# Start-up rework: router weights and gates packed into one load, router and validity sums moved into the warm-up, first loads re-paced

A Trainium2 kernel in raw Bass, reviewed for correctness before it was run.

## The reference

~~~python
import numpy as np
import jax
import jax.numpy as jnp
def _softmax(x, axis=-1):
    return jax.nn.softmax(x, axis=axis)
def _gelu(x):
    return jax.nn.gelu(x, approximate=True)
def _silu(x):
    return jax.nn.silu(x)
def _sigmoid(x):
    return jax.nn.sigmoid(x)
def _layernorm(x, axis=-1, eps=1e-05):
    m = jnp.mean(x, axis=axis, keepdims=True)
    v = jnp.var(x, axis=axis, keepdims=True)
    return (x - m) / jnp.sqrt(v + eps)
def _scatter_add(tgt, idx, src, axis=0):
    return tgt.at[idx].add(src)
def _segment_sum(src, seg, n):
    return jax.ops.segment_sum(src, seg, n)
kernel_name = 'mk_flamingo_gated_d1_seqx_r4_30bc59'
def setup_inputs(seed: int=0):
    np.random.seed(seed)
    _w = jnp.asarray
    def _rec_inputs():
        import jax
        import jax.numpy as jnp
        _rk = jax.random.key(seed)
        x = -0.000125 + 0.9999 * jax.random.normal(jax.random.fold_in(_rk, 1), (32, 112, 512), jnp.float32)
        _lenS = 112 - jax.random.randint(jax.random.fold_in(_rk, 7), (32,), 0, max(1, 112 // 4) + 1, jnp.int32)
        _lenS2 = 375 - jax.random.randint(jax.random.fold_in(_rk, 8), (32,), 0, max(1, 375 // 4) + 1, jnp.int32)
        _ctx_2048P = jax.random.normal(jax.random.fold_in(_rk, 11), (32, 16, 512), jnp.float32)
        _ctx_2048c = jax.random.dirichlet(jax.random.fold_in(_rk, 511), 0.3 * jnp.ones((16,), jnp.float32), (32, 375))
        _ctx_2048t = jnp.einsum('bsk,bkd->bsd', _ctx_2048c, _ctx_2048P)
        _ctx_2048t = _ctx_2048t * jax.lax.rsqrt(jnp.mean(jnp.square(_ctx_2048t)) + 1e-12) * 0.953939
        ctx_2048 = -0.000514642 + 1.00011 * (_ctx_2048t + 0.3 * jax.random.normal(jax.random.fold_in(_rk, 611), (32, 375, 512), jnp.float32))
        _validS = jnp.arange(112)[None, :] < _lenS[:, None]
        _validS2 = jnp.arange(375)[None, :] < _lenS2[:, None]
        _causal = jnp.tril(jnp.ones((112, 112), dtype=bool))
        mask_BxS2_bk0 = jnp.logical_not(jnp.broadcast_to(_validS2[:, :], (32, 375)))
        _g = jax.random.normal(jax.random.fold_in(_rk, 9001), (2, 1), jnp.float32)
        _g = jnp.sign(_g) * jnp.maximum(jnp.abs(_g), 1.0) + (_g == 0) * 1.0
        g_xattn = _g[0]
        g_ffn = _g[1]
        return (x, ctx_2048, mask_BxS2_bk0, g_xattn, g_ffn)
    x, ctx_2048, mask_BxS2_bk0, g_xattn, g_ffn = _rec_inputs()
    def _L0_xattn_setup():
        import jax, jax.numpy as jnp
        import numpy as np
        key = jax.random.key(seed)
        k1, k2, k3 = jax.random.split(key, 3)
        B, S, D, M = (8, 512, 512, 128)
        hidden_states = jax.random.normal(k1, (B, S, D), dtype=jnp.float32)
        memory_tokens = jax.random.normal(k2, (B, M, D), dtype=jnp.float32)
        memory_mask = jax.random.randint(k3, (B, M), 0, 2).astype(jnp.bool_)
        return {'hidden_states': hidden_states, 'memory_tokens': memory_tokens, 'memory_mask': memory_mask}
    _L0_xattn_all = _L0_xattn_setup()
    _L0_xattn_in = {k: v for k, v in _L0_xattn_all.items() if k in ()}
    del _L0_xattn_all
    def _L0_ffn_setup():
        import jax, jax.numpy as jnp
        import numpy as np
        B, S, H, E = (4, 512, 512, 8)
        key = jax.random.key(seed)
        k1, k2, k3 = jax.random.split(key, 3)
        x = jax.random.normal(k1, (B, S, H), dtype=jnp.float32)
        Wg = jax.random.normal(k2, (H, E), dtype=jnp.float32) * 0.02
        W = jax.random.normal(k3, (E, H, H), dtype=jnp.float32) * 0.02
        b = jnp.zeros((E, H), dtype=jnp.float32)
        return {'x': x, 'Wg': Wg, 'W': W, 'b': b}
    _L0_ffn_all = _L0_ffn_setup()
    _L0_ffn_in = {k: v for k, v in _L0_ffn_all.items() if k in ('Wg', 'W', 'b')}
    del _L0_ffn_all
    return {'x': x, 'ctx_2048': ctx_2048, 'mask_BxS2_bk0': mask_BxS2_bk0, 'g_xattn': g_xattn, 'g_ffn': g_ffn, 'L0_ffn_Wg': _L0_ffn_in['Wg'], 'L0_ffn_W': _L0_ffn_in['W'], 'L0_ffn_b': _L0_ffn_in['b']}
def reference(x, ctx_2048, mask_BxS2_bk0, g_xattn, g_ffn, L0_ffn_Wg, L0_ffn_W, L0_ffn_b):
    import jax
    import jax.numpy as jnp
    def _L0_xattn_ref(hidden_states, memory_tokens, memory_mask):
        import jax, jax.numpy as jnp
        import numpy as np
        B, S, D = hidden_states.shape
        scale = 1.0 / jnp.sqrt(jnp.asarray(D, hidden_states.dtype))
        scores = jnp.einsum('bsd,bmd->bsm', hidden_states, memory_tokens) * scale
        neg_inf = jnp.asarray(-1e+30, scores.dtype)
        scores = jnp.where(memory_mask[:, None, :], scores, neg_inf)
        attn = jax.nn.softmax(scores, axis=-1)
        readout = jnp.einsum('bsm,bmd->bsd', attn, memory_tokens)
        valid_b = jnp.any(memory_mask, axis=-1)
        out = jnp.where(valid_b[:, None, None], readout, jnp.zeros_like(readout))
        return out
    def _L0_ffn_ref(x, Wg, W, b):
        import jax, jax.numpy as jnp
        import numpy as np
        B, S, H, E = (4, 512, 512, 8)
        logits = jnp.einsum('bsh,he->bse', x, Wg)
        probs = jax.nn.softmax(logits, axis=-1)
        idx = jnp.argmax(probs, axis=-1)
        onehot = jax.nn.one_hot(idx, E, dtype=x.dtype)
        combine = onehot * probs
        y = jnp.einsum('bsh,ehd->bsed', x, W) + b
        out = jnp.einsum('bsed,bse->bsd', y, combine)
        return out
    x = x + jnp.tanh(g_xattn[0]) * _L0_xattn_ref(_layernorm(x, axis=-1), ctx_2048, mask_BxS2_bk0)
    x = x + jnp.tanh(g_ffn[0]) * _L0_ffn_ref(_layernorm(x, axis=-1), L0_ffn_Wg, L0_ffn_W, L0_ffn_b)
    return x
_drawn_inputs = setup_inputs
def setup_inputs(seed=0):
    import zlib
    import numpy as np
    out = dict(_drawn_inputs(seed))
    spreads = {'L0_ffn_b': (0.0, 0.409)}
    factors = {}
    for name, (base, spread) in spreads.items():
        noise = np.random.default_rng([zlib.crc32(name.encode()), seed]).standard_normal(out[name].shape)
        drawn = base * np.exp(spread * noise) if base else spread * noise
        out[name] = jnp.asarray(drawn.astype(out[name].dtype))
    for name, factor in factors.items():
        out[name] = (out[name] * factor).astype(out[name].dtype)
    return out
~~~

## The kernel before

This version passed the check below.

Parts that the change does not touch are left out, as marked.

~~~python
from contextlib import ExitStack
import concourse.bass as bass
from concourse import mybir
F32 = mybir.dt.float32
F32R = mybir.dt.float32r
BF16 = mybir.dt.bfloat16
I32 = mybir.dt.int32
U32 = mybir.dt.uint32
U8 = mybir.dt.uint8
ALU = mybir.AluOpType
ACT = mybir.ActivationFunctionType
AX = mybir.AxisListType
P = 128
EPS = 1e-5
MASKED = -float(2**104)
TURN = 4
class Stage:
    def __init__(self, eng, name, shift):
        self.eng, self.reg = eng, eng.alloc_register(name)
        eng.reg_mov(self.reg, TURN + shift + 1)
    def number(self, j):
        return j.at + 1 if j.turn is None else self.eng.snap(self.reg)
# ... lines 23 to 25 left out
class Count:
    def __init__(self, at, turn=None):
        self.at, self.turn = at, turn
    def plus(self, n):
# ... lines 30 to 40 left out
    def at_least(self, n):
        least = self.at if self.turn is None else TURN + self.at
        assert self.turn is None or least >= n
        return least >= n
    def within(self, n):
        return self.turn is not None or 0 <= self.at < n
def loop_end(last):
    return (last - 4) // TURN * TURN
def run(eng, first, last, body, loop_from=TURN):
    loop_to = loop_end(last)
    for n in range(first, loop_from):
        body(Count(n))
    with eng.Fori(loop_from // TURN, loop_to // TURN) as turn:
        for at in range(TURN):
            body(Count(at, turn))
    for n in range(loop_to, last):
        body(Count(n))
def build(nc, x, ctx, mask, g_attn, g_ffn, w_gate, w_exp, b_exp, out):
    B, S, D = x.shape
    M = ctx.shape[1]
    E = w_gate.shape[1]
    N = B * S
    KC = D // P
    MC = 3
    MP = M // MC
    MAIN = MP // 16 * 16
    ME = M + M % 2
    SE, MG = S + E, ME + E
    QUAD = S // 32 * 32
    HALF = D // 2
    KS = KC - 1
    SCALE = 1.0 / float(D) ** 0.5
    REGION = 4096
    TILES = (N + E * (P - 1)) // P
    TAIL = loop_end(B + 2)
    SNAP = TAIL - 2
    EARLY = -(-(SNAP * S - E * (P - 1)) // P) // TURN * TURN
    NO_TOKEN = N
    LIST = E * REGION + P
    FILL = 64
    WARM = 40
    assert M == MC * MP and MP <= P and KC * S + E <= 512 and REGION >= N + P and B % TURN == 0 and S < P
    assert TAIL + TURN == B and 2 * TURN < EARLY < TILES
    x_rows = x.rearrange("b s d -> (b s) d")
    mid = nc.dram_tensor("mid_rows", (N + 1, D), F32, kind="Internal").ap()
    lst = nc.dram_tensor("token_list", (LIST, 4), F32, kind="Internal").ap()
    with ExitStack() as stack:
        def sb(name, shape, dt=F32):
            return stack.enter_context(nc.sbuf_tensor(name, shape, dt))
        def ps(name):
            return stack.enter_context(nc.psum_tensor(name, [P, 512], F32))
        def sem(name):
            return stack.enter_context(nc.semaphore(name))
        ident = sb("ident", [P, P])
        ones_bf = sb("ones_bf", [P, P], BF16)
        before = sb("before", [P, P], BF16)
        half = sb("half", [P, 1])
# ... lines 98 to 104 left out
        tile_row = sb("tile_row", [1, TILES - EARLY])
        zeros = sb("zeros", [1, P])
        w_raw = sb("w_raw", [P, 2, D])
        w_hi = sb("w_hi", [P, E * KC * D], F32R)
        w_lo = sb("w_lo", [P, E * KC * D], F32R)
        late = w_lo[:, (B - 2) * D:B * D]
        unused = late[:, 0:FILL * 4].bitcast(F32).rearrange("p (f c) -> p f c", c=4)
        ones = late[:, FILL * 4:FILL * 4 + P].bitcast(F32)
        mask_u8 = late[0:B, D:D + 128].bitcast(U8)[:, 0:M]
        wg_sb = sb("wg_sb", [P, KC, E])
        wg_mid = sb("wg_mid", [P, KC, E])
        mask_add = sb("mask_add", [P, M], BF16)
        wg_part = sb("wg_part", [P, E])
        any_valid = sb("any_valid", [B, 1])
        any_diag = sb("any_diag", [B, B])
        gate_in = sb("gate_in", [P, 2])
        gate_th = sb("gate_th", [P, 2])
        gv = sb("gv", [P, B])
        x_sb = sb("x_sb", [P, 4, D])
        ctx_sb = sb("ctx_sb", [P, 4 * MC, SE + D])
        xn = sb("xn", [S, D])
        xnT_hi = sb("xnT_hi", [P, KS, SE], F32R)
        xnT_lo = sb("xnT_lo", [P, KS, SE], F32R)
        xnT_full = sb("xnT_full", [P, SE])
        ctxT_hi = sb("ctxT_hi", [P, KS, MG], F32R)
# ... lines 130 to 188 left out
        read_both = stack.enter_context(nc.psum_tensor("read_both", [P, 1024], F32))
# ... lines 190 to 194 left out
        rank_ps = small_ps[0:S, P + E:P + 2 * E]
        valid_ps = read_both[:, 0:B]
        warm_ps = small_ps[:, 0:P]
        wg_sum_ps = small_ps[:, 320:320 + E]
        count_ps = prob_ps[0:1, KC * S:KC * S + E]
        row_ps = ctx_ps
        y_ps = score_ps
        def chunks(j):
            return slice(MC * j.slot(4), MC * j.slot(4) + MC)
        gate_ld, wg_ld, b_ld, mask_ld = sem("gate_ld"), sem("wg_ld"), sem("b_ld"), sem("mask_ld")
        w_ld = [sem(f"w_ld{i}") for i in range(2)]
        w_hi_ok, w_lo_ok = sem("w_hi_ok"), sem("w_lo_ok")
        x_ld = [sem(f"x_ld{i}") for i in range(4)]
        ctx_ld = [sem(f"ctx_ld{i}") for i in range(4)]
        fill_st, zero_st = sem("fill_st"), sem("zero_st")
        mid_st = [sem(f"mid_st{i}") for i in range(2)]
        list_st = [sem(f"list_st{i}") for i in range(4)]
        list_ld = [sem(f"list_ld{i}") for i in range(4)]
        row_ld = [sem(f"row_ld{i}") for i in range(4)]
        out_st = [sem(f"out_st{i}") for i in range(4)]
        const = sem("const")
        pad_ok, nm2_ok = sem("pad_ok"), sem("nm2_ok")
        mask_clear, ident_ok, select_ok = sem("mask_clear"), sem("ident_ok"), sem("select_ok")
        fill_ok, zero_ok, mask_ok = sem("fill_ok"), sem("zero_ok"), sem("mask_ok")
        set_dve, any_ok, valid_mm, th_ok, gv_ok = (sem(n) for n in ("set_dve", "any_ok", "valid_mm", "th_ok", "gv_ok"))
        st1_ok, mv1_ok, ve1_ok, rs1_ok, nm1_ok, xn_ok = (
            sem(n) for n in ("st1_ok", "mv1_ok", "ve1_ok", "rs1_ok", "nm1_ok", "xn_ok"))
# ... lines 222 to 241 left out
        CONSTS = 14
        block = stack.enter_context(nc.Block())
        def make_map(eng, step, ok, late, part):
# ... lines 245 to 263 left out
            else:
# ... lines 265 to 270 left out
                eng.tensor_scalar(tile_expert[:, first:first + tiles], t_exp[:, 0:tiles], float(E - 1), None,
                                  ALU.min).then_inc(ok, 1)
                if not late:
                    step(eng.tensor_scalar(cum_cut[:, 1:E + 1], cum[:, :], float(EARLY), None, ALU.min))
                    eng.tensor_tensor(done[:, 0:E], cum_cut[:, 1:E + 1], cum_cut[:, 0:E], ALU.subtract).then_inc(ok, 1)
        @block.sync
        def _(sp):
            def load(j):
                sp.dma_start(x_sb[0:S, j.slot(4), :], x_rows[bass.ds(j.times(S), S), :]).then_inc(x_ld[j.slot(4)], 16)
                rows_of = ctx[bass.ds(j.times(1), 1), :, :].rearrange("o (p c) d -> p (o c) d", c=MC)
                sp.dma_start(ctx_sb[0:MAIN, chunks(j), SE:], rows_of[0:MAIN, :, :]).then_inc(ctx_ld[j.slot(4)], 16)
                sp.dma_start(ctx_sb[MAIN:MP, chunks(j), SE:], rows_of[MAIN:MP, :, :]).then_inc(ctx_ld[j.slot(4)], 16)
            def load_w(w):
                sp.dma_start(w_raw[:, w.slot(2), :], w_exp[bass.ds(w.times(P), P), :]).then_inc(w_ld[w.slot(2)], 16)
            load(Count(0))
            sp.wait_ge(x_ld[0], 16)
            load(Count(1))
            load_w(Count(0))
            sp.wait_ge(ctx_ld[0], 32)
            load(Count(2))
            sp.wait_ge(ctx_ld[1], 32)
            load_w(Count(1))
            load(Count(3))
            sp.wait_ge(fill_ok, 2)
            sp.dma_start(lst[0:E * REGION, :].rearrange("(p n r) c -> p n (r c)", p=P, r=FILL),
                         unused[:, :, :].rearrange("p (n r) c -> p n (r c)", n=1).to_broadcast([P, E * REGION // (P * FILL), FILL * 4])
                         ).then_inc(fill_st, 16)
            sp.dma_start(lst[E * REGION:LIST, :], unused[:, 0, :]).then_inc(fill_st, 16)
            sp.wait_ge(zero_ok, 1)
            sp.dma_start(mid[N:N + 1, :].rearrange("o (k p) -> o k p", p=P),
                         zeros[:, :].rearrange("o (k p) -> o k p", k=1).to_broadcast([1, KC, P])).then_inc(zero_st, 16)
            def batch(i):
                if i.plus(2).within(B):
# ... lines 304 to 321 left out
            def load_bias(e):
                sp.dma_start(biases[:, e, :], b_exp[e:e + 1, :].to_broadcast([P, D])).then_inc(b_ld, 16)
            sp.wait_ge(read_mm, B - 3)
            for e in range(0, MC):
# ... lines 326 to 345 left out
        def _(pool):
            pool.memset(ones_bf[:, :], 1.0).then_inc(const, 1)
            pool.memset(ident[:, :], 0.0).then_inc(ident_ok, 1)
            pool.memset(mask_add[:, :], 0.0).then_inc(mask_clear, 1)
            pool.wait_ge(ident_ok, 1)
            pool.affine_select(out=ident[:, :], in_=ident[:, :], compare_op=ALU.not_equal, fill=1.0, base=0,
                               pattern=[[-1, P]], channel_multiplier=1).then_inc(ident_ok, 1)
            pool.memset(ones[:, :], 1.0).then_inc(const, 1)
            pool.memset(half[:, :], -0.5).then_inc(const, 1)
            pool.memset(eps[:, :], EPS).then_inc(const, 1)
            pool.memset(minus[:, :], -1.0).then_inc(const, 1)
            if ME > M:
                pool.memset(ctxT_hi[:, :, M:ME].bitcast(F32), 0.0).then_inc(pad_ok, 1)
# ... lines 359 to 362 left out
            pool.memset(unused[:, :, 0:1], float(NO_TOKEN)).then_inc(fill_ok, 1)
            pool.wait_ge(const, 5)
            filing = Stage(pool, "filing", -2)
            gathering = Stage(pool, "gathering", 4)
# ... lines 367 to 390 left out
            def stats2(j):
# ... lines 392 to 396 left out
                if w.within(B):
                    pool.wait_ge(w_ld[w.slot(2)], w.rounds(2) * 16 + 16)
                    pool.wait_ge(w_hi_ok, w.times(1, 1))
                pool.wait_ge(ve2_ok, j.times(2, 1))
# ... lines 401 to 414 left out
            def router_constants():
                pool.iota(token_ids[:, :], [[S, B]], base=0, channel_multiplier=1).then_inc(const, 1)
                pool.memset(zeros[:, :], 0.0).then_inc(zero_ok, 1)
                pool.affine_select(out=before[:, :], in_=ones_bf[:, :], compare_op=ALU.is_gt, fill=0.0, base=0,
                                   pattern=[[1, P]], channel_multiplier=-1).then_inc(const, 1)
                pool.iota(rev[:, :], [[-1, E]], base=E, channel_multiplier=0,
                          allow_small_or_imprecise_dtypes=True).then_inc(const, 1)
                pool.iota(acc_f[:, :], [[REGION, E]], base=0, channel_multiplier=0,
                          allow_small_or_imprecise_dtypes=True).then_inc(const, 1)
                pool.wait_ge(const, 9)
                pool.affine_select(out=acc[:, :], in_=acc_f[:, :], compare_op=ALU.is_ge, fill=0.0, base=-(P - 1),
                                   pattern=[[0, E]], channel_multiplier=1).then_inc(acc_ok, 1)
                pool.affine_select(out=upto[:, :, :], in_=ones[0:1, 0:E * E].rearrange("o (f e) -> o f e", e=E),
                                   compare_op=ALU.is_ge, fill=0.0, base=0,
                                   pattern=[[1, E], [-1, E]], channel_multiplier=0).then_inc(const, 1)
                pool.iota(tile_no[:, :, :], [[1, TILES - EARLY], [0, E]], base=0, channel_multiplier=0,
                          allow_small_or_imprecise_dtypes=True).then_inc(const, 1)
                pool.iota(tile_row[:, :], [[P, TILES - EARLY]], base=0, channel_multiplier=0,
                          allow_small_or_imprecise_dtypes=True).then_inc(const, 1)
                pool.memset(done[:, :], 0.0).then_inc(const, 1)
                pool.memset(cum_cut[:, 0:1], 0.0).then_inc(const, 1)
            def batch(i):
                at = i.at if i.turn is None else 0
                if i.plus(-1).within(B):
                    stats2(i.plus(-1))
                elif i.within(B):
                    pool.wait_ge(w_ld[i.slot(2)], 16)
                    pool.wait_ge(w_hi_ok, 1)
                    split(i)
                if at in (B - 1, B + 1):
                    tile(Count(-2 if at == B - 1 else 1))
                if i.plus(-2).within(B):
                    if i.plus(-2).at == 0 and i.turn is None:
                        pool.wait_ge(fill_st, 32)
                    file(i.plus(-2))
                if i.within(B):
                    name(i)
                if i.plus(3).within(B):
                    stats1(i.plus(3))
                if at == -2:
                    router_constants()
            def gather(t):
                b = t.slot(4)
                now = gathering.number(t)
                if t.at_least(4):
                    pool.wait_ge(y_ok, now - 4)
                elif t.at == 0:
                    for s in range(2):
                        pool.wait_ge(mid_st[s], 16 * (SNAP // 2))
                if not t.at_least(4):
                    pool.wait_ge(x2_ok, B - 3 + t.at)
                pool.wait_ge(take_ok, now)
                gathering.begin(t)
                source = mid[0:SNAP * S, :] if t.turn is None and t.at < 2 * TURN else mid
                pool.indirect_dma_start(rows[:, b, :], None, source,
                                        bass.IndirectOffsetOnAxis(take[:, b:b + 1], 0)).then_inc(row_ld[b], 16)
# ... lines 471 to 483 left out
            def batch_and_tiles(i):
                batch(i)
                at = i.at if i.turn is None else 0
                if at == B - 2:
                    tile(Count(-4))
# ... lines 489 to 491 left out
                    tile(Count(0))
            run(pool, -3, B + 2, batch_and_tiles)
            pool.wait_ge(zero_st, 16)
            for s in range(2):
                pool.wait_ge(mid_st[s], 16 * (B // 2))
            run(pool, 2, TILES, tile)
        @block.scalar
        def _(act):
            act.dma_start(mask_u8[:, :], mask).then_inc(mask_ld, 16)
            act.dma_start(wg_sb[:, :, :], w_gate.rearrange("(k p) e -> p k e", p=P)).then_inc(wg_ld, 16)
            act.dma_start(gate_in[:, 0:1], g_attn.rearrange("(a b) -> a b", a=1).to_broadcast([P, 1])).then_inc(gate_ld, 16)
            act.dma_start(gate_in[:, 1:2], g_ffn.rearrange("(a b) -> a b", a=1).to_broadcast([P, 1])).then_inc(gate_ld, 16)
            def gates():
                act.wait_ge(gate_ld, 32)
                act.activation(gate_th[:, :], gate_in[:, :], ACT.Tanh).then_inc(th_ok, 1)
            def ctx_part(j, k):
                act.wait_ge(ctxT_mm, j.times(4, k + 1))
                if k == 0 and j.at_least(1):
                    act.wait_ge(score_mm, j.times(1))
                if k < KS:
                    act.activation(ctxT_hi[:, k, 0:M], ctx_ps[k % 2][:, 0:M], ACT.Copy).then_inc(ctxT_hi_ok, 1)
                else:
                    act.activation(ctxT_full[:, 0:M], ctx_ps[k % 2][:, 0:M], ACT.Copy).then_inc(ctxT_full_ok, 1)
            def normal(t):
                act.wait_ge(row_ld[t.slot(4)], t.rounds(4) * 16 + 16)
                if t.at_least(2):
                    act.wait_ge(rnT_mm, t.times(1, -1))
                else:
                    act.wait_ge(w_lo_ok, B - 1 + t.at)
                act.activation(rn[:, t.slot(2), :], rows[:, t.slot(4), :], ACT.Identity,
# ... lines 522 to 527 left out
            def turned_rows(t):
# ... lines 529 to 531 left out
                act.activation(rnT_hi[:, t.slot(2), :], row_ps[t.slot(2)][:, :], ACT.Copy).then_inc(rnT_hi_ok, 1)
            def weights(j):
                a = j.slot(2)
                act.wait_ge(nbias_ok, j.times(1, 1))
# ... lines 536 to 548 left out
            def turned_weights(j):
# ... lines 550 to 552 left out
                act.activation(ctx_sb[0:MP, chunks(j), 0:SE],
                               prob_ps[0:MP, 0:MC * SE].rearrange("p (c s) -> p c s", c=MC), ACT.Copy).then_inc(prT_ok, 1)
            def turned_x(j):
                act.wait_ge(xnT_mm, j.times(1, 1))
                if j.at_least(1):
# ... lines 558 to 567 left out
            def batch(i):
# ... lines 569 to 578 left out
                if j.within(B):
                    act.wait_ge(lsh_ok, j.times(1, 1))
                    act.wait_ge(rs2_ok, j.times(1, 1))
                    act.activation(lexp[:, :], lsh[:, j.slot(2), :], ACT.Exp, scale=pay[:, j.slot(4), 2:3],
                                   accum_out=lsum[:, j.slot(2):j.slot(2) + 1]).then_inc(lsum_ok, 1)
                if i.within(B) and at < B - 2:
                    turned_weights(i)
                if soon.within(B):
                    ctx_part(soon, 0)
                    ctx_part(soon, 1)
                if at == B - 2:
                    router_rows(ahead)
                    weights(ahead)
                if at == B:
                    turned_rows(Count(1))
                    normal(Count(2))
                if soon.within(B):
                    if at != -2:
                        turned_x(soon)
                    ctx_part(soon, 2)
                if ahead.within(B):
                    act.wait_ge(w_ld[ahead.slot(2)], ahead.rounds(2) * 16 + 16)
                if soon.within(B):
                    ctx_part(soon, 3)
                    if at == -2:
                        turned_x(soon)
                        gates()
                if ahead.within(B):
                    if at == B - 2:
                        turned_weights(ahead)
                    else:
                        router_rows(ahead)
                    act.activation(w_hi[:, bass.ds(ahead.times(D), D)], w_raw[:, ahead.slot(2), :], ACT.Copy
                                   ).then_inc(w_hi_ok, 1)
                    if at != B - 2:
                        weights(ahead)
                if at == B - 1:
                    normal(Count(0))
            run(act, -2, B + 2, batch)
            run(act, 3, TILES, tile)
        @block.vector
        def _(dve):
            dve.wait_ge(mask_ld, 16)
            dve.wait_ge(mask_clear, 1)
            dve.tensor_scalar(mask_add[0:B, :].rearrange("b (c p) -> b c p", c=MC),
# ... lines 624 to 628 left out
            def stats1(j):
                a = j.slot(2)
                dve.wait_ge(x_ld[j.slot(4)], j.rounds(4) * 16 + 16)
                dve.bn_stats(st1[:, a, :], x_sb[0:S, j.slot(4), :]).then_inc(st1_ok, 1)
            def aggregate1(j):
                a = j.slot(2)
                now = aggregating1.number(j)
                if j.at_least(2):
                    dve.wait_ge(nm1_ok, j.times(1, -1))
                dve.wait_ge(st1_ok, now)
                aggregating1.begin(j)
                dve.bn_aggr(mv1[:, a, :], st1[:, a, :]).then_inc(mv1_ok, 1)
            def sum_router():
                dve.wait_ge(wg_ld, 16)
                dve.tensor_reduce(wg_part[:, :], wg_sb[:, :, :].rearrange("p k e -> p e k"), AX.X, ALU.add).then_inc(wg_part_ok, 1)
            def mark_valid():
                dve.wait_ge(ident_ok, 2)
                dve.tensor_copy(ident_bf[:, :], ident[:, :]).then_inc(select_ok, 1)
                dve.wait_ge(mask_ok, 2)
                dve.tensor_scalar(any_diag[:, :], ident[0:B, 0:B], any_valid[:, :], None, ALU.mult).then_inc(any_ok, 1)
            def which_valid():
                dve.wait_ge(valid_mm, 1)
                dve.wait_ge(th_ok, 1)
                dve.tensor_scalar(gv[:, :], valid_ps, gate_th[:, 0:1], None, ALU.mult).then_inc(gv_ok, 1)
            def center_router():
                dve.wait_ge(wg_mm, 1)
                dve.scalar_tensor_tensor(wg_mid[:, :, :], wg_sum_ps.rearrange("p (o e) -> p o e", o=1).to_broadcast([P, KC, E]),
                                         -1.0 / D, wg_sb[:, :, :], ALU.mult, ALU.add).then_inc(wg_ok, 1)
                dve.wait_ge(wg_ok, 1)
                dve.tensor_copy(xnT_hi[:, :, S:SE], wg_mid[:, 0:KS, :]).then_inc(wg_ok, 1)
# ... lines 659 to 666 left out
            def constants_ready():
                dve.wait_ge(gv_ok, 1)
                dve.wait_ge(const, CONSTS)
                dve.wait_ge(acc_ok, 1)
            def residual(j):
# ... lines 672 to 738 left out
            def tile(i):
# ... lines 740 to 751 left out
                if t.within(TILES):
# ... lines 753 to 757 left out
                    if t.turn is None and t.at == 0:
                        dve.wait_ge(b_ld, 16 * E)
                        dve.wait_ge(early_map_ok, 2)
                    expert = dve.value_load(tile_expert[0:1, bass.ds(t.times(1), 1)], min_val=0, max_val=E - 1)
# ... lines 762 to 778 left out
            def read_counts(late):
                dve.wait_ge(count_mm, late + 1)
                dve.wait_ge(prT_ok, B if late else TAIL + 1)
                dve.tensor_scalar(cnt_i[:, :], count_ps, float(P - 1) if late else 0.0, None, ALU.add
                                  ).then_inc(count_ok, 1)
# ... lines 784 to 803 left out
            def greatest(j):
                a = j.slot(2)
                dve.wait_ge(score_mm, j.times(1, 1))
                dve.tensor_reduce(nmax[:, a:a + 1], score_ps[a][0:S, 0:M], AX.X, ALU.max, negate=True
                                  ).then_inc(max_ok, 1)
            def exp_bias(j):
                a = j.slot(2)
                dve.wait_ge(max_ok, j.times(1, 1))
# ... lines 812 to 814 left out
            def batch(i):
# ... lines 816 to 843 left out
                if at == TAIL:
                    read_counts(0)
                if i.plus(1).within(B) and at != -1:
                    greatest(i.plus(1))
                    x_logits(i.plus(1))
                if i.plus(1).within(B) and at != -1:
                    exp_bias(i.plus(1))
                if soon.within(B):
                    low_part(soon, 0)
                    low_part(soon, 1)
                if at == -2:
                    center_router()
                if at == B + 1:
                    tile(Count(1))
                if at == B - 1:
                    tile(Count(-2))
                if gated.within(B):
                    place(gated)
                if soon.within(B) and at != -2:
                    turned_x(soon)
                if soon.within(B):
                    low_part(soon, 2)
                if later.within(B) and at != -1:
                    stats1(later)
                if at == -1:
                    greatest(Count(0))
                    x_logits(Count(0))
                    stats1(later)
                    exp_bias(Count(0))
                if soon.within(B) and at == -2:
                    turned_x(soon)
                if later.within(B):
                    aggregate1(later)
                if at == -3:
                    sum_router()
                    mark_valid()
                if at == -1:
                    which_valid()
                    constants_ready()
            def turned_x(j):
                dve.wait_ge(xnT_hi_ok, j.times(1, 1))
                dve.tensor_tensor(xnT_lo[:, :, 0:S], xT_ps[:, 0:KS * S].rearrange("p (k s) -> p k s", k=KS),
                                  xnT_hi[:, :, 0:S].bitcast(F32), ALU.subtract).then_inc(xnT_ok, 1)
                dve.tensor_copy(xnT_full[:, 0:S], xT_ps[:, KS * S:KC * S]).then_inc(xnT_full_ok, 1)
            run(dve, -3, B + 2, batch_and_tiles)
            for n in range(2, 2 * TURN):
                tile(Count(n))
# ... lines 891 to 899 left out
        def _(pe):
            def ctx_turn(j, k):
                if k == 0:
                    pe.wait_ge(ctx_ld[j.slot(4)], j.rounds(4) * 32 + 32)
                if k >= 2:
                    pe.wait_ge(ctxT_ok, j.times(KS, k - 1))
# ... lines 906 to 909 left out
                for c in range(MC):
                    last = pe.transpose(ctx_ps[k % 2][:, c * MP:(c + 1) * MP],
                                        ctx_sb[0:MP, MC * j.slot(4) + c, SE + k * P:SE + (k + 1) * P], ident[0:MP, 0:MP])
                    if c == MC - 1:
                        last.then_inc(ctxT_mm, 1)
            def x_turn(j):
                pe.wait_ge(xn_ok, j.times(1, 1))
                for k in range(KC):
# ... lines 918 to 920 left out
            def scores(j):
# ... lines 922 to 930 left out
                pe.matmul(score_ps[a][0:SE, 0:MG], xnT_full[:, :], ctxT_full[:, :], start=False, stop=False)
                pe.matmul(score_ps[a][0:S, 0:M], ident_bf[:, bass.ds(j.times(1), 1)].to_broadcast([P, S]), mask_add[:, :],
                          start=False, stop=True).then_inc(score_mm, 1)
            def turn_weights(j):
                pe.wait_ge(pr_ok, j.times(1, 1))
                for c in range(MC):
                    last = pe.transpose(prob_ps[0:MP, c * SE:(c + 1) * SE], pr[:, c * MP:(c + 1) * MP],
                                        ident[0:SE, 0:SE])
                last.then_inc(prT_mm, 1)
            def ranks(j):
                a = j.slot(2)
                pe.wait_ge(hot_ok, j.times(1, 1))
                pe.wait_ge(acc_ok, j.times(1, 1))
                pe.matmul(rank_ps, ones_bf[:, 0:S], acc[:, :], start=True, stop=False)
                pe.matmul(rank_ps, before[0:S, 0:S], hot[:, a, :], start=False, stop=True).then_inc(rank_mm, 1)
            def read_out(j, c):
                a = j.slot(2)
                if c == 0:
                    pe.wait_ge(prT_ok, j.times(1, 1))
                    if j.at_least(1):
                        pe.wait_ge(x2_ok, j.times(1))
                        pe.wait_ge(lg_ok, j.times(1))
                turned = ctx_sb[0:MP, MC * j.slot(4) + c, :]
                pe.matmul(read_a, turned[:, 0:S], turned[:, S:SE + HALF], start=(c == 0), stop=(c == MC - 1))
                last = pe.matmul(read_b, turned[:, 0:S], turned[:, SE + HALF:], start=(c == 0), stop=(c == MC - 1))
                if c == MC - 1:
                    last.then_inc(read_mm, 1)
            def expert_of(t):
                return pe.value_load(tile_expert[0:1, bass.ds(t.times(1), 1)], min_val=0, max_val=E - 1)
            def tile(i):
                expert = expert_of(i) if i.within(TILES) else None
                turn_rows(i.plus(1))
                products(i, expert)
            def turn_rows(t):
                if t.within(TILES):
                    a = t.slot(2)
                    pe.wait_ge(rn_ok, t.times(1, 1))
                    if t.at_least(2):
                        pe.wait_ge(rnT_ok, t.times(1, -1))
                    for k in range(KC):
                        last = pe.transpose(row_ps[a][:, k * P:(k + 1) * P], rn[:, a, k * P:(k + 1) * P], ident[:, :])
                    last.then_inc(rnT_mm, 1)
# ... lines 973 to 989 left out
            def count():
                pe.matmul(count_ps, ones_bf[0:S, 0:1], acc[0:S, :], start=True, stop=True).then_inc(count_mm, 1)
            def last_turns():
                ranks(Count(B - 2))
                turn_rows(Count(1))
            def batch(i):
                if i.turn is None and i.at == B:
                    pe.wait_ge(w_lo_ok, B)
                    pe.wait_ge(early_map_ok, 2)
                    products(Count(0), expert_of(Count(0)), last_turns)
                if i.turn is None and i.at == B + 1:
                    tile(Count(1))
                at = i.at if i.turn is None else 0
                scored, now, turned = i.plus(1), i, i.plus(2)
                if at == -1:
                    pe.wait_ge(select_ok, 1)
                    pe.wait_ge(mask_ok, 2)
                    pe.wait_ge(wg_ok, 7)
                    if ME > M:
                        pe.wait_ge(pad_ok, 3)
                if at == -1:
                    ctx_turn(turned, 0)
                    ctx_turn(turned, 1)
                if at == B - 2:
                    pe.wait_ge(xnT_ok, B)
                    pe.wait_ge(xnT_full_ok, B)
                    turn_weights(now)
                if scored.within(B):
                    scores(scored)
                if at == TAIL:
                    pe.wait_ge(acc_ok, SNAP + 1)
                    count()
                if now.within(B) and at < B - 2:
                    turn_weights(now)
                if turned.within(B) and at != -1:
                    ctx_turn(turned, 0)
                    ctx_turn(turned, 1)
                if at == -2:
                    router_sum()
                if at == B - 1:
                    for c in range(MC):
                        read_out(now, c)
                if at == B - 2:
                    read_out(now, 0)
                    read_out(now, 1)
                if i.plus(-2).within(B) and at != B:
                    ranks(i.plus(-2))
                if now.within(B) and at < B - 2:
                    read_out(now, 0)
                if at == B - 1:
                    tile(Count(-1))
                if at == TAIL:
                    pe.wait_ge(count_ok, 1)
                if turned.within(B):
                    if at != -2:
                        x_turn(turned)
                    ctx_turn(turned, 2)
                    ctx_turn(turned, 3)
                    if at == -2:
                        x_turn(turned)
                        valid_sum()
                if at == B - 2:
                    read_out(now, 2)
                    turn_weights(scored)
                if now.within(B) and at < B - 2:
                    read_out(now, 1)
                if now.within(B) and at < B - 2:
                    read_out(now, 2)
            def router_sum():
                pe.wait_ge(const, 2)
                pe.wait_ge(wg_part_ok, 1)
                pe.matmul(wg_sum_ps, ones[:, :], wg_part[:, :], start=True, stop=True).then_inc(wg_mm, 1)
            def valid_sum():
                pe.wait_ge(any_ok, 1)
                pe.matmul(valid_ps, ones[0:B, :], any_diag[:, :], start=True, stop=True).then_inc(valid_mm, 1)
            pe.wait_ge(const, 1)
            for n in range(WARM):
                pe.matmul(warm_ps, ones_bf[:, :], ones_bf[:, :], start=True, stop=True)
            pe.wait_ge(ident_ok, 2)
            for n in range(-2, 0):
                batch(Count(n))
            pe.wait_ge(const, 9)
            pe.wait_ge(gv_ok, 1)
            run(pe, 0, B + 2, batch)
            tile(Count(2))
            pe.wait_ge(acc_ok, B + 1)
            count()
            for t in range(3, 2 * TURN):
                tile(Count(t))
            pe.wait_ge(late_map_ok, 2)
            run(pe, 2 * TURN, TILES, tile, loop_from=2 * TURN)
_INS = ["x", "ctx_2048", "mask_BxS2_bk0", "g_xattn", "g_ffn", "L0_ffn_Wg", "L0_ffn_W", "L0_ffn_b"]
def kernel(**inputs):
    import numpy as _np
    import concourse.bacc as _bacc
    from concourse import mybir as _mybir
    from concourse.bass_utils import run_bass_kernel_spmd as _run
    nc = _bacc.Bacc("TRN2", target_bir_lowering=False, num_devices=1)
    arrays, args = {}, []
    for name in _INS:
        a = _np.ascontiguousarray(inputs[name])
        if name == "L0_ffn_W":
            a = a.reshape(-1, a.shape[-1])
        arrays[f"in_{name}"] = a
        args.append(nc.dram_tensor(f"in_{name}", a.shape, _mybir.dt.from_np(a.dtype), kind="ExternalInput").ap())
    b, s, d = inputs["x"].shape
    out = nc.dram_tensor("out_rows", (b * s, d), _mybir.dt.float32, kind="ExternalOutput").ap()
    build(nc, *args, out)
    r = _run(nc, [arrays], core_ids=[0])
    return r.results[0]["out_rows"].reshape(b, s, d)
~~~

## The change

The change shortens the time before the first batch. The router weights and both gate scalars are packed on the host into one `small` array, so one DMA replaces three. The tanh, the router column sum and the mask-validity sum then run during the TensorE warm-up, with sixteen more warm-up matmuls behind them. The first batches take the steady-state order of transposes and copies, the sync queue paces its first loads on the context semaphores, and waits on constants move to their first real use.

~~~diff
--- before.py
+++ after.py
@@ -54,12 +54,12 @@
         for at in range(TURN):
             body(Count(at, turn))
     for n in range(loop_to, last):
         body(Count(n))
-def build(nc, x, ctx, mask, g_attn, g_ffn, w_gate, w_exp, b_exp, out):
+def build(nc, x, ctx, mask, small, w_exp, b_exp, out):
     B, S, D = x.shape
     M = ctx.shape[1]
-    E = w_gate.shape[1]
+    E = b_exp.shape[0]
     N = B * S
     KC = D // P
     MC = 3
     MP = M // MC
@@ -77,9 +77,9 @@
     EARLY = -(-(SNAP * S - E * (P - 1)) // P) // TURN * TURN
     NO_TOKEN = N
     LIST = E * REGION + P
     FILL = 64
-    WARM = 40
+    WARM, WARM_MORE = 40, 16
     assert M == MC * MP and MP <= P and KC * S + E <= 512 and REGION >= N + P and B % TURN == 0 and S < P
     assert TAIL + TURN == B and 2 * TURN < EARLY < TILES
     x_rows = x.rearrange("b s d -> (b s) d")
     mid = nc.dram_tensor("mid_rows", (N + 1, D), F32, kind="Internal").ap()
@@ -110,15 +110,15 @@
         late = w_lo[:, (B - 2) * D:B * D]
         unused = late[:, 0:FILL * 4].bitcast(F32).rearrange("p (f c) -> p f c", c=4)
         ones = late[:, FILL * 4:FILL * 4 + P].bitcast(F32)
         mask_u8 = late[0:B, D:D + 128].bitcast(U8)[:, 0:M]
-        wg_sb = sb("wg_sb", [P, KC, E])
         wg_mid = sb("wg_mid", [P, KC, E])
         mask_add = sb("mask_add", [P, M], BF16)
         wg_part = sb("wg_part", [P, E])
         any_valid = sb("any_valid", [B, 1])
         any_diag = sb("any_diag", [B, B])
-        gate_in = sb("gate_in", [P, 2])
+        small_sb = sb("small_sb", [P, KC * E + 2])
+        wg_sb, gate_in = small_sb[:, 0:KC * E].rearrange("p (k e) -> p k e", e=E), small_sb[:, KC * E:]
         gate_th = sb("gate_th", [P, 2])
         gv = sb("gv", [P, B])
         x_sb = sb("x_sb", [P, 4, D])
         ctx_sb = sb("ctx_sb", [P, 4 * MC, SE + D])
@@ -200,9 +200,9 @@
         row_ps = ctx_ps
         y_ps = score_ps
         def chunks(j):
             return slice(MC * j.slot(4), MC * j.slot(4) + MC)
-        gate_ld, wg_ld, b_ld, mask_ld = sem("gate_ld"), sem("wg_ld"), sem("b_ld"), sem("mask_ld")
+        small_ld, b_ld, mask_ld = sem("small_ld"), sem("b_ld"), sem("mask_ld")
         w_ld = [sem(f"w_ld{i}") for i in range(2)]
         w_hi_ok, w_lo_ok = sem("w_hi_ok"), sem("w_lo_ok")
         x_ld = [sem(f"x_ld{i}") for i in range(4)]
         ctx_ld = [sem(f"ctx_ld{i}") for i in range(4)]
@@ -282,15 +282,15 @@
                 sp.dma_start(ctx_sb[MAIN:MP, chunks(j), SE:], rows_of[MAIN:MP, :, :]).then_inc(ctx_ld[j.slot(4)], 16)
             def load_w(w):
                 sp.dma_start(w_raw[:, w.slot(2), :], w_exp[bass.ds(w.times(P), P), :]).then_inc(w_ld[w.slot(2)], 16)
             load(Count(0))
-            sp.wait_ge(x_ld[0], 16)
+            sp.wait_ge(ctx_ld[0], 16)
             load(Count(1))
             load_w(Count(0))
-            sp.wait_ge(ctx_ld[0], 32)
+            sp.wait_ge(ctx_ld[1], 16)
             load(Count(2))
-            sp.wait_ge(ctx_ld[1], 32)
             load_w(Count(1))
+            sp.wait_ge(ctx_ld[2], 16)
             load(Count(3))
             sp.wait_ge(fill_ok, 2)
             sp.dma_start(lst[0:E * REGION, :].rearrange("(p n r) c -> p n (r c)", p=P, r=FILL),
                          unused[:, :, :].rearrange("p (n r) c -> p n (r c)", n=1).to_broadcast([P, E * REGION // (P * FILL), FILL * 4])
@@ -450,9 +450,9 @@
                 if i.within(B):
                     name(i)
                 if i.plus(3).within(B):
                     stats1(i.plus(3))
-                if at == -2:
+                if at == -3:
                     router_constants()
             def gather(t):
                 b = t.slot(4)
                 now = gathering.number(t)
@@ -497,14 +497,11 @@
             run(pool, 2, TILES, tile)
         @block.scalar
         def _(act):
             act.dma_start(mask_u8[:, :], mask).then_inc(mask_ld, 16)
-            act.dma_start(wg_sb[:, :, :], w_gate.rearrange("(k p) e -> p k e", p=P)).then_inc(wg_ld, 16)
-            act.dma_start(gate_in[:, 0:1], g_attn.rearrange("(a b) -> a b", a=1).to_broadcast([P, 1])).then_inc(gate_ld, 16)
-            act.dma_start(gate_in[:, 1:2], g_ffn.rearrange("(a b) -> a b", a=1).to_broadcast([P, 1])).then_inc(gate_ld, 16)
-            def gates():
-                act.wait_ge(gate_ld, 32)
-                act.activation(gate_th[:, :], gate_in[:, :], ACT.Tanh).then_inc(th_ok, 1)
+            act.dma_start(small_sb[:, :], small).then_inc(small_ld, 16)
+            act.wait_ge(small_ld, 16)
+            act.activation(gate_th[:, :], gate_in[:, :], ACT.Tanh).then_inc(th_ok, 1)
             def ctx_part(j, k):
                 act.wait_ge(ctxT_mm, j.times(4, k + 1))
                 if k == 0 and j.at_least(1):
                     act.wait_ge(score_mm, j.times(1))
@@ -592,26 +589,25 @@
                 if at == B:
                     turned_rows(Count(1))
                     normal(Count(2))
                 if soon.within(B):
-                    if at != -2:
-                        turned_x(soon)
+                    turned_x(soon)
                     ctx_part(soon, 2)
-                if ahead.within(B):
+                if ahead.within(B) and at != -1:
                     act.wait_ge(w_ld[ahead.slot(2)], ahead.rounds(2) * 16 + 16)
                 if soon.within(B):
                     ctx_part(soon, 3)
-                    if at == -2:
-                        turned_x(soon)
-                        gates()
                 if ahead.within(B):
                     if at == B - 2:
                         turned_weights(ahead)
                     else:
                         router_rows(ahead)
+                    if at == -1:
+                        weights(ahead)
+                        act.wait_ge(w_ld[0], 16)
                     act.activation(w_hi[:, bass.ds(ahead.times(D), D)], w_raw[:, ahead.slot(2), :], ACT.Copy
                                    ).then_inc(w_hi_ok, 1)
-                    if at != B - 2:
+                    if at not in (-1, B - 2):
                         weights(ahead)
                 if at == B - 1:
                     normal(Count(0))
             run(act, -2, B + 2, batch)
@@ -638,9 +634,9 @@
                 dve.wait_ge(st1_ok, now)
                 aggregating1.begin(j)
                 dve.bn_aggr(mv1[:, a, :], st1[:, a, :]).then_inc(mv1_ok, 1)
             def sum_router():
-                dve.wait_ge(wg_ld, 16)
+                dve.wait_ge(small_ld, 16)
                 dve.tensor_reduce(wg_part[:, :], wg_sb[:, :, :].rearrange("p k e -> p e k"), AX.X, ALU.add).then_inc(wg_part_ok, 1)
             def mark_valid():
                 dve.wait_ge(ident_ok, 2)
                 dve.tensor_copy(ident_bf[:, :], ident[:, :]).then_inc(select_ok, 1)
@@ -850,36 +846,32 @@
                     exp_bias(i.plus(1))
                 if soon.within(B):
                     low_part(soon, 0)
                     low_part(soon, 1)
-                if at == -2:
-                    center_router()
                 if at == B + 1:
                     tile(Count(1))
                 if at == B - 1:
                     tile(Count(-2))
                 if gated.within(B):
                     place(gated)
-                if soon.within(B) and at != -2:
+                if soon.within(B):
                     turned_x(soon)
-                if soon.within(B):
                     low_part(soon, 2)
                 if later.within(B) and at != -1:
                     stats1(later)
                 if at == -1:
                     greatest(Count(0))
                     x_logits(Count(0))
+                    exp_bias(Count(0))
                     stats1(later)
-                    exp_bias(Count(0))
-                if soon.within(B) and at == -2:
-                    turned_x(soon)
                 if later.within(B):
                     aggregate1(later)
                 if at == -3:
                     sum_router()
                     mark_valid()
+                    center_router()
+                    which_valid()
                 if at == -1:
-                    which_valid()
                     constants_ready()
             def turned_x(j):
                 dve.wait_ge(xnT_hi_ok, j.times(1, 1))
                 dve.tensor_tensor(xnT_lo[:, :, 0:S], xT_ps[:, 0:KS * S].rearrange("p (k s) -> p k s", k=KS),
@@ -938,8 +930,10 @@
                                         ident[0:SE, 0:SE])
                 last.then_inc(prT_mm, 1)
             def ranks(j):
                 a = j.slot(2)
+                if j.turn is None and j.at == 0:
+                    pe.wait_ge(const, 9)
                 pe.wait_ge(hot_ok, j.times(1, 1))
                 pe.wait_ge(acc_ok, j.times(1, 1))
                 pe.matmul(rank_ps, ones_bf[:, 0:S], acc[:, :], start=True, stop=False)
                 pe.matmul(rank_ps, before[0:S, 0:S], hot[:, a, :], start=False, stop=True).then_inc(rank_mm, 1)
@@ -949,8 +943,10 @@
                     pe.wait_ge(prT_ok, j.times(1, 1))
                     if j.at_least(1):
                         pe.wait_ge(x2_ok, j.times(1))
                         pe.wait_ge(lg_ok, j.times(1))
+                    else:
+                        pe.wait_ge(gv_ok, 1)
                 turned = ctx_sb[0:MP, MC * j.slot(4) + c, :]
                 pe.matmul(read_a, turned[:, 0:S], turned[:, S:SE + HALF], start=(c == 0), stop=(c == MC - 1))
                 last = pe.matmul(read_b, turned[:, 0:S], turned[:, SE + HALF:], start=(c == 0), stop=(c == MC - 1))
                 if c == MC - 1:
@@ -1006,11 +1002,8 @@
                     pe.wait_ge(mask_ok, 2)
                     pe.wait_ge(wg_ok, 7)
                     if ME > M:
                         pe.wait_ge(pad_ok, 3)
-                if at == -1:
-                    ctx_turn(turned, 0)
-                    ctx_turn(turned, 1)
                 if at == B - 2:
                     pe.wait_ge(xnT_ok, B)
                     pe.wait_ge(xnT_full_ok, B)
                     turn_weights(now)
@@ -1020,13 +1013,11 @@
                     pe.wait_ge(acc_ok, SNAP + 1)
                     count()
                 if now.within(B) and at < B - 2:
                     turn_weights(now)
-                if turned.within(B) and at != -1:
+                if turned.within(B):
                     ctx_turn(turned, 0)
                     ctx_turn(turned, 1)
-                if at == -2:
-                    router_sum()
                 if at == B - 1:
                     for c in range(MC):
                         read_out(now, c)
                 if at == B - 2:
@@ -1040,15 +1031,11 @@
                     tile(Count(-1))
                 if at == TAIL:
                     pe.wait_ge(count_ok, 1)
                 if turned.within(B):
-                    if at != -2:
-                        x_turn(turned)
+                    x_turn(turned)
                     ctx_turn(turned, 2)
                     ctx_turn(turned, 3)
-                    if at == -2:
-                        x_turn(turned)
-                        valid_sum()
                 if at == B - 2:
                     read_out(now, 2)
                     turn_weights(scored)
                 if now.within(B) and at < B - 2:
@@ -1064,29 +1051,35 @@
                 pe.matmul(valid_ps, ones[0:B, :], any_diag[:, :], start=True, stop=True).then_inc(valid_mm, 1)
             pe.wait_ge(const, 1)
             for n in range(WARM):
                 pe.matmul(warm_ps, ones_bf[:, :], ones_bf[:, :], start=True, stop=True)
+            router_sum()
+            valid_sum()
+            for n in range(WARM_MORE):
+                pe.matmul(warm_ps, ones_bf[:, :], ones_bf[:, :], start=True, stop=True)
             pe.wait_ge(ident_ok, 2)
             for n in range(-2, 0):
                 batch(Count(n))
-            pe.wait_ge(const, 9)
-            pe.wait_ge(gv_ok, 1)
             run(pe, 0, B + 2, batch)
             tile(Count(2))
             pe.wait_ge(acc_ok, B + 1)
             count()
             for t in range(3, 2 * TURN):
                 tile(Count(t))
             pe.wait_ge(late_map_ok, 2)
             run(pe, 2 * TURN, TILES, tile, loop_from=2 * TURN)
-_INS = ["x", "ctx_2048", "mask_BxS2_bk0", "g_xattn", "g_ffn", "L0_ffn_Wg", "L0_ffn_W", "L0_ffn_b"]
+_INS = ["x", "ctx_2048", "mask_BxS2_bk0", "small", "L0_ffn_W", "L0_ffn_b"]
 def kernel(**inputs):
     import numpy as _np
     import concourse.bacc as _bacc
     from concourse import mybir as _mybir
     from concourse.bass_utils import run_bass_kernel_spmd as _run
     nc = _bacc.Bacc("TRN2", target_bir_lowering=False, num_devices=1)
     arrays, args = {}, []
+    gate_rows = _np.asarray(inputs["L0_ffn_Wg"])
+    gate_rows = gate_rows.reshape(-1, 128, gate_rows.shape[1]).transpose(1, 0, 2).reshape(128, -1)
+    scalars = [_np.broadcast_to(_np.asarray(inputs[n]).reshape(1, 1), (128, 1)) for n in ("g_xattn", "g_ffn")]
+    inputs = dict(inputs, small=_np.concatenate([gate_rows] + scalars, axis=1))
     for name in _INS:
         a = _np.ascontiguousarray(inputs[name])
         if name == "L0_ffn_W":
             a = a.reshape(-1, a.shape[-1])
~~~

## The check

The check is the build for the chip, then a run in the instruction-level simulator with its race detector on. The run must end, and the outputs must be finite and agree with the reference within bounds. The ways it can end:

A. it passes
B. a data race: two accesses to the same memory (SBUF, PSUM or DRAM) that nothing orders, a PSUM bank conflict among them
C. a semaphore race: a wait that different increments can meet, or an increment or clear that is not ordered with a wait and can change what the wait sees
D. deadlock or hang: instructions wait on each other for ever, whether the build finds the cycle, the simulator stops, or the run times out
E. NaN or inf turns up in an output or on the way
F. wrong values: finite, but they differ from the reference by more than the check allows
G. a read of memory that was never written or still holds another tile's data, or an access out of bounds
H. the build refuses the kernel: no space, an operand or instruction that the hardware rules do not allow, or a check of the builder such as low-precision accumulation
I. the chip stops the program with an error

## The review, before the run

**PSUM bank of `small_ps` (least trust).** `warm_ps = small_ps[:, 0:P]` and `wg_sum_ps = small_ps[:, 320:320 + E]` are columns of one 512-column fp32 tensor, which is one 2 KiB bank.
- Before, all warm-up matmuls preceded `router_sum()`. PE's next wait covering this bank was `pe.wait_ge(wg_ok, 7)`, which follows DVE's read.
- Now PE runs 40 warm matmuls, `router_sum()`, `valid_sum()`, then 16 more matmuls into `warm_ps`. Nothing between `wg_mm` and those 16 waits for DVE to finish reading `wg_sum_ps`.
- DVE runs `sum_router`, `mark_valid`, `center_router`. `center_router` needs only `wg_mm` 1 and reads `wg_sum_ps`, on all 128 partitions, through a broadcast along the free `KC` axis.
- PE's only later gate is `any_ok`, which DVE raises in `mark_valid`, before that read. Both engines are released together. Sixteen matmuls at roughly 50 to 107 ns each span about 1 to 1.7 µs, so the short DVE read can fall inside them.
- The columns are disjoint, so the sixteen matmuls do not overwrite the router sum. The Trainium skill's PSUM page nevertheless counts a TensorE write and a VectorE read in one bank and quadrant as a collision, whatever the columns.
- The older code respects this. `count_ps` lies at columns 448 to 456 of `prob_ps`, beyond the 360 columns of turned weights. DVE still waits on `prT_ok`, and PE still waits on `count_ok` at `TAIL`.

**Pacing waits on `ctx_ld`.** Each `load(j)` posts two DMAs of 16 on `ctx_ld[j]`. The old wait of 32 needed both. The new `sp.wait_ge(ctx_ld[0], 16)`, and the same for slots 1 and 2, can be met by the 112-row part, the 13-row part or a mixture. The Trainium skill's DMA page says transfers on one queue are not ordered. No data hangs on these waits, since PE still waits for 32. They are nonetheless ambiguous, and a strict semaphore check could object.

**`read_both`.** `valid_sum` writes `valid_ps` and DVE reads it in `which_valid`. PE's next write is `read_out(Count(0), 0)`, which now takes `pe.wait_ge(gv_ok, 1)` in the `else` branch. Safe.

**Constants.** The `const` total is still 14, all from Pool in order. `router_sum` waits for 2, which covers `ones`. `ranks` waits for 9 at batch 0, before `before` is used, and later trips follow in program order. Safe.

**Deadlock.**
- DVE at -3 waits for `wg_mm` and `valid_mm`. PE's sums need `wg_part_ok` and `any_ok`, which DVE raised earlier in the same trip.
- `th_ok` comes from ACT's first activation, gated only by `small_ld`.
- At -2 PE now runs transposes 0 and 1, x, then 2 and 3. ACT (`ctx_part`, `turned_x`) and DVE (`low_part`, `turned_x`) follow that order.
- At -1 `scores(0)` precedes `ctx_turn(1, 0)`. ACT's `score_mm` wait is therefore met, and PE does not need `greatest(0)`.
- ACT runs `weights(0)` before its `w_hi` copy. `nbias_ok` comes from DVE's own -1 trip, so there is no cycle.

**Shared transpose bank.** ACT still copies x first, and DVE follows on `xnT_hi_ok`. The reorder at -2 keeps that handover.

**Layout.** `small` is [128, 34] fp32. The reshape and transpose give `(k p) e -> p (k e)`, and the two gates fill columns 32 and 33. `E = b_exp.shape[0]` is 8, and the arguments match `_INS`. ACT and DVE both wait for `small_ld` 16, a single DMA.

**Numerics.** The arithmetic is unchanged. The extra warm-up results are not consumed, and their start flag clears bits, not the router sum's data.

Chances: A 11%, B 51%, C 29%, D 3%, E 1%, F 1%, G 1%, H 2%, I 1%.

Forecast: B

## The result

The version failed with a semaphore race.

~~~text
SemaphoreRace: SP (I-56) waits for semaphore $111 ctx_ld0 >= 16, which can be met by SP (I-53) (incremented it to 16) and also by SP (I-54) (incremented it to 32): on hardware the wait may pass after either.
~~~

## The repair

A later version passed the same check. Against the failing version:

~~~diff
--- before.py
+++ after.py
@@ -188,19 +188,19 @@
         score_ps = [ps("score_ps0"), ps("score_ps1")]
         read_both = stack.enter_context(nc.psum_tensor("read_both", [P, 1024], F32))
         read_a, read_b = read_both[0:S, 512 - HALF - E:512], read_both[0:S, 512:512 + HALF]
         read_ps, pg_ps = read_both[0:S, 512 - HALF:512 + HALF], read_both[0:S, 512 - HALF - E:512 - HALF]
         prob_ps = ps("prob_ps")
         xT_ps = prob_ps
         small_ps = ps("small_ps")
         rank_ps = small_ps[0:S, P + E:P + 2 * E]
         valid_ps = read_both[:, 0:B]
-        warm_ps = small_ps[:, 0:P]
+        warm_ps = score_ps[1][:, 0:P]
         wg_sum_ps = small_ps[:, 320:320 + E]
         count_ps = prob_ps[0:1, KC * S:KC * S + E]
         row_ps = ctx_ps
         y_ps = score_ps
         def chunks(j):
             return slice(MC * j.slot(4), MC * j.slot(4) + MC)
         small_ld, b_ld, mask_ld = sem("small_ld"), sem("b_ld"), sem("mask_ld")
         w_ld = [sem(f"w_ld{i}") for i in range(2)]
         w_hi_ok, w_lo_ok = sem("w_hi_ok"), sem("w_lo_ok")
@@ -277,25 +277,25 @@
         def _(sp):
             def load(j):
                 sp.dma_start(x_sb[0:S, j.slot(4), :], x_rows[bass.ds(j.times(S), S), :]).then_inc(x_ld[j.slot(4)], 16)
                 rows_of = ctx[bass.ds(j.times(1), 1), :, :].rearrange("o (p c) d -> p (o c) d", c=MC)
                 sp.dma_start(ctx_sb[0:MAIN, chunks(j), SE:], rows_of[0:MAIN, :, :]).then_inc(ctx_ld[j.slot(4)], 16)
                 sp.dma_start(ctx_sb[MAIN:MP, chunks(j), SE:], rows_of[MAIN:MP, :, :]).then_inc(ctx_ld[j.slot(4)], 16)
             def load_w(w):
                 sp.dma_start(w_raw[:, w.slot(2), :], w_exp[bass.ds(w.times(P), P), :]).then_inc(w_ld[w.slot(2)], 16)
             load(Count(0))
-            sp.wait_ge(ctx_ld[0], 16)
+            sp.wait_ge(st1_ok, 1)
             load(Count(1))
             load_w(Count(0))
-            sp.wait_ge(ctx_ld[1], 16)
+            sp.wait_ge(xnT_ok, 1)
             load(Count(2))
+            sp.wait_ge(ctx_ld[1], 32)
             load_w(Count(1))
-            sp.wait_ge(ctx_ld[2], 16)
             load(Count(3))
             sp.wait_ge(fill_ok, 2)
             sp.dma_start(lst[0:E * REGION, :].rearrange("(p n r) c -> p n (r c)", p=P, r=FILL),
                          unused[:, :, :].rearrange("p (n r) c -> p n (r c)", n=1).to_broadcast([P, E * REGION // (P * FILL), FILL * 4])
                          ).then_inc(fill_st, 16)
             sp.dma_start(lst[E * REGION:LIST, :], unused[:, 0, :]).then_inc(fill_st, 16)
             sp.wait_ge(zero_ok, 1)
             sp.dma_start(mid[N:N + 1, :].rearrange("o (k p) -> o k p", p=P),
                          zeros[:, :].rearrange("o (k p) -> o k p", k=1).to_broadcast([1, KC, P])).then_inc(zero_st, 16)
~~~

## Which parts matter

Each of these was run through the same check:

- only the part of the repair at lines 197 to 197 (from `warm_ps = small_ps[:, 0:P]`) of the failing version: failed with a semaphore race, as before
- only the part of the repair at lines 286 to 292 (from `sp.wait_ge(ctx_ld[0], 16)`) of the failing version: failed with a data race ("PsumBankConflict: PSUM bank conflict (core 0): DVE READ(small_ps) and the earlier PE WRITE(small_ps) both use PSUM bank 7, partitions 0-31, and nothing orders them: the earlier instruction is PE instruction #58 and engine DVE is only synchronized with PE instructions through #41. Two engines may not access one 2048-byte PSUM bank within the same 32-partition quadrant at the same time, reads included and whether or not their bytes overlap (here partitions 0-127 on PE and 0-127 on DVE): the bank is one single-ported RAM per partition and the hardware does ")

## Why

**The fault.** Each `load(j)` posts two transfers on one semaphore. One is `sp.dma_start(ctx_sb[0:MAIN, chunks(j), SE:], ...)`, the other `sp.dma_start(ctx_sb[MAIN:MP, chunks(j), SE:], ...)`, and both end in `.then_inc(ctx_ld[j.slot(4)], 16)`. After one load the semaphore's total is therefore 32.

The change replaced `sp.wait_ge(x_ld[0], 16)` with `sp.wait_ge(ctx_ld[0], 16)`, directly after `load(Count(0))`. When SP reaches that wait, only these two transfers have been posted on `ctx_ld[0]`, so they are the tool's I-53 and I-54. In code order the 112-row part takes the count to 16 and the 13-row part takes it to 32. A wait for 16 passes at either count and does not say which transfer has landed. That is the message word for word: "can be met by SP (I-53) (incremented it to 16) and also by SP (I-54) (incremented it to 32)".

The version before had no such wait. `x_ld[0]` receives one transfer before its wait for 16, and the `ctx_ld` waits asked for the full 32. The new waits `sp.wait_ge(ctx_ld[1], 16)` and `sp.wait_ge(ctx_ld[2], 16)` have the same form as the first. The tool stopped at the first, so no run reports on the other two.

**A second fault behind it.** The run with only lines 286 to 292 repaired gets past the semaphore race and stops on a bank conflict. `center_router` on DVE reads `wg_sum_ps` after waiting only for `wg_mm`. Meanwhile the sixteen added warm-up matmuls write `warm_ps`, other columns of the same `small_ps` bank. Counting matmuls from one, 40 warm-ups make `router_sum` number 41, `valid_sum` number 42 and the last added warm-up number 58. This fits the tool's "PE instruction #58" and "only synchronized with PE instructions through #41".

**The repair.**
- The pacing lines remove the reported race. SP now waits for `st1_ok` 1, then `xnT_ok` 1, then `ctx_ld[1]` at 32. The first two are progress marks of compute on batch 0. The third is the full sum of both transfers, so it cannot pass before both have landed.
- This cures the race: no wait for a partial count remains. The pacing of the loads changes with it.
- `warm_ps = score_ps[1][:, 0:P]` has nothing to do with the semaphore race. Run alone, it fails as before. It cures the second fault by moving the warm-up writes out of the bank that DVE reads. Nothing consumes the warm-up values.

Both parts are needed for a pass.

**Not settled.** No run shows whether simply writing 32 in the three `ctx_ld` waits, together with the `warm_ps` move, would pass. That would be a smaller repair (not run). The effect of each pacing line by itself was not run either.

## On a chip

The semaphore race looks harmless to data on a chip. By the code, these SP waits only pace later loads into other slots, while PE still waits for `j.rounds(4) * 32 + 32` before it reads `ctx_sb`. The second fault can do harm if the two accesses overlap in time: the Trainium skill's page "PSUM — Partial Sum Buffer" says a TensorE write meeting a VectorE read in one bank and quadrant raises an error and can corrupt the read.

## The review in hindsight

The review named the cause exactly. It saw that "Each `load(j)` posts two DMAs of 16 on `ctx_ld[j]`" and that the wait "can be met by the 112-row part, the 13-row part or a mixture". It then chose B and gave C 29%.

The statement "No data hangs on these waits" agrees with the code, and "a strict semaphore check could object" was right too. The ranking was the error: it seems to have weighed the wait by the damage it could do. The class asked about was a wait that different increments can meet, which needs no damaged data.

The order of the two faults could also have been weighed from the code. The bad wait is SP's first wait, behind three `dma_start` calls. The bank conflict needs forty warm-up matmuls, `router_sum` and DVE's `mark_valid` first.

The B fault it described is real: the run with only the pacing lines repaired reports it, with the same two engines and the same bank. The review found both faults and ranked them wrongly.

## What to carry to other kernels

When a change edits a wait value, add up every increment, from any engine, that can reach that semaphore before the wait passes. If two transfers post 16 each and nothing else does, a count below 32 does not say that both have landed, and here the race detector rejected 16 although the wait merely paced issue. When work is inserted between a matmul and the read of its result, check which PSUM bank the new writes use, since disjoint columns do not help. After one fault is found, keep looking: here two independent ones had to be repaired before the check passed.
